# A change to a kernel

A Trainium2 kernel in raw Bass. Each change is traced through the code before it is run; then its result is given, and at the end why.

## The inputs

From the reference program:

~~~python
kernel_name = 'mk_adaln_d4_jaxref_r8_7a2975'
~~~

The reference program's inputs, by name, type and shape:

~~~text
L0_attn_x: float32 [8, 256, 128]
L0_attn_W_qkv: float32 [128, 384]
L0_attn_b_qkv: float32 [384]
L0_attn_W_out: float32 [128, 128]
L0_attn_b_out: float32 [128]
L0_ffn_norm1_w: float32 [128]
L0_ffn_norm2_w: float32 [128]
L0_ffn_Wq: float32 [128, 128]
L0_ffn_Wdkv: float32 [64, 128]
L0_ffn_Wuk: float32 [128, 64]
L0_ffn_Wuv: float32 [128, 64]
L0_ffn_Wo: float32 [128, 128]
L0_ffn_ln_g: float32 [64]
L0_ffn_ln_b: float32 [64]
L0_ffn_gate_w: float32 [4, 128]
L0_ffn_gate_b: float32 [4]
L0_ffn_W1: float32 [4, 512, 128]
L0_ffn_b1: float32 [4, 512]
L0_ffn_W2: float32 [4, 128, 512]
L0_ffn_b2: float32 [4, 128]
L0_c: float32 [8, 128]
L0_wmod: float32 [128, 768]
L1_attn_Wq: float32 [128, 128]
L1_attn_bq: float32 [128]
L1_attn_Wk: float32 [128, 128]
L1_attn_bk: float32 [128]
L1_attn_Wv: float32 [128, 128]
L1_attn_bv: float32 [128]
L1_attn_Wo: float32 [128, 128]
L1_attn_bo: float32 [128]
L1_attn_entropy_ema: float32 [16]
L1_attn_entropy_threshold: float32 [16]
L1_ffn_router_w: float32 [32, 128]
L1_ffn_router_bias: float32 [32]
L1_ffn_gate_w: float32 [32, 128, 128]
L1_ffn_up_w: float32 [32, 128, 128]
L1_ffn_down_w: float32 [32, 128, 128]
L1_ffn_sgate_w: float32 [512, 128]
L1_ffn_sup_w: float32 [512, 128]
L1_ffn_sdown_w: float32 [128, 512]
L1_c: float32 [8, 128]
L1_wmod: float32 [128, 768]
L2_attn_wq: float32 [128, 128]
L2_attn_bq: float32 [128]
L2_attn_wk: float32 [128, 128]
L2_attn_bk: float32 [128]
L2_attn_wv: float32 [128, 128]
L2_attn_bv: float32 [128]
L2_attn_wo: float32 [128, 128]
L2_attn_bo: float32 [128]
L2_ffn_proj: float32 [128, 16]
L2_ffn_C1: float32 [16, 64]
L2_ffn_Win1: float32 [129, 64]
L2_ffn_Wout1: float32 [512, 64]
L2_ffn_C2: float32 [16, 64]
L2_ffn_Win2: float32 [513, 64]
L2_ffn_Wout2: float32 [128, 64]
L2_c: float32 [8, 128]
L2_wmod: float32 [128, 768]
L3_attn_ln_gamma: float32 [128]
L3_attn_ln_beta: float32 [128]
L3_attn_w_qkv: float32 [128, 3072]
L3_attn_w_out: float32 [1024, 128]
L3_ffn_gate_w: float32 [1, 128, 8]
L3_ffn_experts: float32 [8, 128, 128]
L3_c: float32 [8, 128]
L3_wmod: float32 [128, 768]
~~~

## The kernel

This version passes the check below. Parts that the changes do not touch are left out, as marked.

~~~python
import numpy as np
from contextlib import ExitStack
import concourse.bass as bass
from concourse import mybir
F32 = mybir.dt.float32
BF16 = mybir.dt.bfloat16
I32 = mybir.dt.int32
ALU = mybir.AluOpType
ACT = mybir.ActivationFunctionType
AX = mybir.AxisListType
P = 128
B, S, D = 8, 256, 128
T = S // P
H = 16
HD = D // H
HPG = 2
NG = H // HPG
PARTS = 3
# ... lines 19 to 24 left out
E0, C0 = 4, 4
E1, TOP1, SH1 = 32, 4, 4
EA = E1 + SH1
DOWN_AT = 3 * D + 2 * E1 + 2 * EA * P
E2, R2, O2 = 16, 64, 4
E3 = 8
M3 = S // E3
ROUNDS3 = 8
# ... lines 33 to 49 left out
PHASES = ["l0_attn", "l0_ffn", "l1_attn", "l1_ffn", "l2_attn", "l2_ffn", "l3_attn", "l3_ffn", "l3_out"]
WEIGHED = PHASES[:-1]
PAIRS = B // 2
PASSES = {**dict.fromkeys(PHASES, B), "l1_ffn": PAIRS, "l2_ffn": PAIRS, "l3_ffn": 1, "l3_out": PAIRS}
# ... lines 54 to 78 left out
class Signal:
    def __init__(self, sem, per, passes=PASSES, before=0):
        self.sem, self.per = sem, per
        self.base = {}
        total = before
        for ph in PHASES:
            self.base[ph] = total
# ... lines 86 to 92 stand in the diff
RUNS = {"l0_attn": (0, 2 * B), "l2_attn": (2 * B, B)}
MODS = {"l0_attn": 0, "l1_attn": 6, "l2_attn": 8}
# ... lines 95 to 101 left out
GROUP = H // 2
PV_COLS = 32
COL_GROUPS = P // PV_COLS
PV_STEP = COL_GROUPS * PV_COLS + HD + 1
ROUNDS = GROUP // COL_GROUPS
# ... lines 107 to 119 left out
    def __init__(self, sem, per, first=0):
        self.sem, self.per, self.first = sem, per, first
    def __call__(self, m, n):
        return (m - self.first) * self.per + n
def adaln_program(nc, x_in, c_in, const_in, ali_in, weights_in, out):
    ctx = ExitStack()
    with ctx:
        def sb(name, shape, dt=F32):
            return ctx.enter_context(nc.sbuf_tensor(name, shape, dt))
        def signal(name, **per):
            return Signal(ctx.enter_context(nc.semaphore(name)), per)
        def wide_signal(name, **per):
            return Signal(ctx.enter_context(nc.semaphore(name)), per, ONCE)
# ... lines 133 to 139 left out
        def C(name, rows=P):
            at, n = consts_at[name]
            return const[0:rows, at:at + n]
        places = {ph: offsets(COLUMNS[ph]) for ph in WEIGHED}
        region = [sb(f"weights{i}", [P, max(places[ph][1] for ph in WEIGHED[i::2])]) for i in range(2)]
        def W(ph, name, rows=P):
            at, n = places[ph][0][name]
            return region[WEIGHED.index(ph) % 2][0:rows, at:at + n]
        silu_c = sb("silu_c", [P, 4 * B])
        silu_b = sb("silu_b", [P, P])
        ones = sb("ones", [P, P])
        identb = sb("identb", [P, P], BF16)
# ... lines 152 to 168 left out
        gap = sb("gap", [P, 1])
# ... lines 170 to 178 left out
        kT = sb("kT", [P, NG3, S])
# ... lines 180 to 187 left out
        O = sb("O", [P, T, H * HD3])
        big = sb("big", [P, ROWS1, S])
        small = [sb(f"small{i}", [P, T * E1]) for i in range(10)]
# ... lines 191 to 216 left out
        masks3 = sb("masks3", [P, T, B, E3])
        gates_all = V[:, 0, :].rearrange("p (b d) -> p b d", b=B)
        N16 = B * T
        def rows(first, n):
            return big[:, first:first + n, :].rearrange("p r k -> p (r k)")
        feats = big[:, 0:B, :]
        normed = rows(8, 8).rearrange("p (j d) -> p j d", d=D)
        silu_8 = rows(16, 4).rearrange("p (b n) -> p b n", b=B)
# ... lines 225 to 229 left out
        one, total = rows(29, 1)[:, 0:N16], rows(29, 1)[:, N16:2 * N16]
        top8 = rows(29, 1)[:, 128:256].rearrange("p (j e) -> p j e", e=8)
        weights_all = rows(30, 2).rearrange("p (j e) -> p j e", e=E1)
        ranks_gate, ranks_z = big[:, 20:28, :], big[0:R2, 8:16, :]
        pair_feat = O[:, 0, 0:2 * S]
        pair_sum = O[:, 1, 0:2 * S].rearrange("p (j d) -> p j d", d=D)
        pair_weight = O[:, 0, 512:640].rearrange("p (j e) -> p j e", e=E1)
        pair_rank2 = O[R2:2 * R2, 0, 512:1024]
        colmax = sb("colmax", [P, T * B * E3])
# ... lines 239 to 244 stand in the diff
        staging = rows(16, 16)
        v_room = [staging[:, 1224 * i:1224 * (i + 1)] for i in range(3)] + [kT[:].rearrange("p g n -> p (g n)")[:, 0:1224]]
# ... lines 247 to 311 left out
        heads = dict.fromkeys(attn, H)
# ... lines 313 to 316 left out
        x_loaded, c_loaded, const_loaded, silu_done, masks_ready, stored = map(
            once, ("x_loaded", "c_loaded", "const_loaded", "silu_done", "masks_ready", "stored"))
        fixed_ready = once("fixed_ready")
        loaded = [once(f"weights_loaded_{ph}") for ph in WEIGHED]
# ... lines 321 to 328 stand in the diff
        wide_ready = wide_signal("wide_ready", **dict.fromkeys(wide, PAIRS))
        wide_turned = wide_signal("wide_turned", **dict.fromkeys(wide, PAIRS))
# ... lines 331 to 337 stand in the diff
        proj_psum = signal("proj_psum", **n_proj)
        qkv_ready = signal("qkv_ready", **n_qkv)
# ... lines 340 to 343 left out
        max_ready = signal("max_ready", **heads)
        probs_ready = signal("probs_ready", **heads)
# ... lines 346 to 352 stand in the diff
            tally(n, 1) for n in ("norm_var", "norm_rstd", "normed_ready", "norm_turned", "norm_feat"))
        qk_psum, qk_taken, value_psum, value_taken, parts_split = (
# ... lines 355 to 381 left out
        front_rstd = signal("front_rstd", **n_front_norm)
        front_ready = signal("front_ready", **n_front_turn)
# ... lines 384 to 392 stand in the diff
        keep_exp, keep_exped, keep_count = once("keep_exp"), once("keep_exped"), once("keep_count")
        down_loaded, sign_done = once("down_loaded"), once("sign_done")
        keys_taken, guess_ready = (signal(n, l1_attn=1) for n in ("keys_taken", "guess_ready"))
        guess_psum = signal("guess_psum", l1_attn=4)
# ... lines 397 to 403 stand in the diff
        bisect_step = signal("bisect_step", l1_attn=SEARCH_STEPS * BISECT_RAISES)
# ... lines 405 to 411 left out
        z_psum = Signal(ctx.enter_context(nc.semaphore("z_psum")), {"l2_ffn": 1}, before=PAIRS)
        z_ready = signal("z_ready", l2_ffn=1)
# ... lines 414 to 419 stand in the diff
        scaled = signal("scaled", l3_attn=H)
# ... lines 421 to 424 left out
        def both(row):
            return row.unsqueeze(1).to_broadcast([P, T, row.shape[1]])
# ... lines 427 to 444 left out
        def expand_half(queue, m, u):
            for i in range(HPG):
                for slot, of in enumerate(SLOTS):
                    to = slice(64 * i + HD * slot, 64 * i + HD * slot + HD)
                    at = slice((2 * i + u) * HD * HALF, (2 * i + u + 1) * HD * HALF)
                    queue.dma_start(stacks[m % STACKS][to, u * HALF:(u + 1) * HALF], pair_of(m, at, *of)).then_inc(stack_in[u].sem, 16)
# ... lines 451 to 477 left out
        def _(sp):
# ... lines 479 to 483 left out
            sp.dma_start(silu_c[:], c_in).then_inc(c_loaded, 16)
            sp.dma_start(const[:], const_in).then_inc(const_loaded, 16)
            sp.wait_ge(masks_ready, 6)
            sp.dma_start(future[64:P, :], future[0:64, :]).then_inc(masks_ready, 16)
            sp.dma_start(future_t[0:64, :], future_t[64:P, :]).then_inc(masks_ready, 16)
            sp.wait_ge(stacks_clear, 1)
            stage = staging.rearrange("p (g side n) -> p g side n", side=2, n=S)
            for i in range(HPG):
                at = 64 * i + STACK_ROWS
                sp.dma_start(stage[at:at + ALI_ROWS], ali_in[i].rearrange("r (g side n) -> r g side n", side=2, n=S)).then_inc(ali_loaded, 16)
            for i in range(HPG):
                sp.dma_start(stage[64 * i + MAX_ROW:64 * i + FULL_ROWS, :, 1, :], ones_f).then_inc(ali_loaded, 16)
            def expand_l1(b, ph="l1_attn"):
                sp.wait_ge(parts_ready.sem, parts_ready(ph, b, 1))
                for u in range(2):
                    if b:
                        sp.wait_ge(scores_psum.sem, scores_psum(ph, b - 1, (u + 1) * H // 2))
                    for i in range(HPG):
                        for slot, of in enumerate(SLOTS):
                            to = slice(64 * i + HD * slot, 64 * i + HD * slot + HD)
                            at = slice((2 * i + u) * HD * HALF, (2 * i + u + 1) * HD * HALF)
                            sp.dma_start(stack[to, u * HALF:(u + 1) * HALF], pair(at, *of)).then_inc(stacked[u].sem, 16)
            def expand_piped(ph):
                first, many = RUNS[ph]
                if ph == "l2_attn":
                    sp.wait_ge(stacks_clear, 8)
                    for st in stacks:
                        for i in range(HPG):
                            sp.dma_start(st[64 * i + MAX_ROW:64 * i + FULL_ROWS, :, 1, :], ones_h).then_inc(ali_loaded, 16)
                    sp.wait_ge(ali_loaded, 16 * HPG * (2 + STACKS))
                else:
                    sp.wait_ge(stacks_clear, 4)
                for m in range(first, first + many):
                    sp.wait_ge(parts_split.sem, parts_split(m, 1))
                    if B <= m < B + STACKS:
                        sp.wait_ge(turned_psum.sem, turned_psum(m - STACKS, NU))
                        for i in range(HPG):
                            at = 64 * i + STACK_ROWS
                            sp.dma_start(stacks[m % STACKS][at:at + ALI_ROWS, :, 0, :], no_bias).then_inc(bias_gone, 16)
                    for u in range(2 if m > first else 1):
                        if m > first:
                            sp.wait_ge(stack_in[u].sem, stack_in[u](m, 0))
                        if m >= first + STACKS:
                            sp.wait_ge(turned_psum.sem, turned_psum(m - STACKS, 3 * u + 3))
                        expand_half(sp, m, u)
            load(1)
            for i, ph in enumerate(WEIGHED):
                if 1 <= i < len(WEIGHED) - 1:
                    sp.wait_ge(pass_done.sem, pass_done(ph, 0, 1))
                    if ph == "l1_ffn":
                        n = places[ph][1]
                        sp.dma_start(region[i % 2][:, DOWN_AT:n], weights_in[ph][:, DOWN_AT:n]).then_inc(down_loaded, 16)
                    load(i + 1)
                if ph in RUNS:
                    expand_piped(ph)
# ... lines 539 to 547 stand in the diff
            nc.gpsimd.memset(future[:], 0.0).then_inc(masks_ready, 1)
            nc.gpsimd.memset(future_t[:], 0.0).then_inc(masks_ready, 1)
            pool.wait_ge(masks_ready, 3)
            nc.gpsimd.affine_select(out=identb[:], in_=identb[:], compare_op=ALU.not_equal, fill=1.0, base=0,
                                    pattern=[[-1, P]], channel_multiplier=1).then_inc(masks_ready, 1)
            nc.gpsimd.affine_select(out=future[:], in_=future[:], compare_op=ALU.is_ge, fill=MASKED, base=0,
                                    pattern=[[-1, P]], channel_multiplier=1).then_inc(masks_ready, 1)
            nc.gpsimd.affine_select(out=future_t[:], in_=future_t[:], compare_op=ALU.is_ge, fill=MASKED, base=0,
# ... lines 556 to 560 left out
            def l3_scale(h, ph="l3_attn"):
# ... lines 562 to 565 left out
                nc.gpsimd.tensor_tensor(row, row, rinv[:, h % H, :].unsqueeze(2).to_broadcast([P, T, S]), ALU.mult).then_inc(scaled.sem, 1)
            def l3_rope_sum(n, j, ph="l3_attn"):
# ... lines 568 to 571 left out
                to = (queries3, keys3)[j][:, n % SLOTS3, :]
                nc.gpsimd.tensor_tensor(to, turns3[j][0], turns3[j][1], ALU.add).then_inc(qkv_ready.sem, 1)
# ... lines 574 to 596 left out
            def split_max(m, u):
# ... lines 598 to 602 left out
                to = nmax_parts[u].rearrange("p (t i r a) -> p t i r a", t=T, i=HPG, r=PARTS)
# ... lines 604 to 621 left out
            def prepare_piped(ph):
                if ph == "l0_attn":
                    pool.wait_ge(stacks_clear, 4)
                for i in range(2):
                    for t in range(T):
                        link(nc.gpsimd.memset(v_padded[i][t][:, 0:H * PV_COLS], 0.0))
                        for u in range(2):
                            at = u * GROUP * PV_COLS
                            to = v_padded[i][t][:, at:at + ROUNDS * PV_STEP].rearrange("p (i c) -> p i c", i=ROUNDS)[:, :, HD:HD + COL_GROUPS * PV_COLS]
# ... lines 631 to 695 left out
            def guess(b, ph="l1_attn"):
                value, step = guesses[b % 3][:, 0, :], guesses[b % 3][:, 1, :]
# ... lines 698 to 708 left out
            def start_ends(b, ph="l1_attn"):
                at, step = b % 2, guesses[b % 3][:, 1, :]
# ... lines 711 to 781 left out
            for ph in WEIGHED:
# ... lines 783 to 795 left out
                if ph == "l3_ffn":
                    pool.wait_ge(routes_ready, 1)
                    nc.gpsimd.partition_all_reduce(colmax[:], routes[:].rearrange("p t b e -> p (t b e)"), P,
                                                   bass.bass_isa.ReduceOp.max).then_inc(sink_max, 1)
        @block.tensor
        def _(pe):
            mm = nc.tensor.matmul
# ... lines 803 to 817 stand in the diff
                        last = nc.tensor.transpose(pb[2 + u][:, i * P:(i + 1) * P], normed[:, 4 * u + i, :], C("ident"))
                    last.then_inc(wide_turned.sem, 1)
                n = W(ph, logits).shape[1]
                for u in range(PAIRS):
                    pe.wait_ge(wide_feat.sem, wide_feat(ph, 0, u + 1))
                    for j in range(4 * u, 4 * u + 4):
                        last = mm(pb[1][:, j * n:(j + 1) * n], feats[:, j // T, j % T * P:(j % T + 1) * P], W(ph, logits),
                                  start=True, stop=True)
                last.then_inc(wide_logits.sem, 1)
            def mod_piped(ph):
                pe.wait_ge(pass_done.sem, pass_done(ph, 0, 1))
                layer = PHASES.index(ph) // 2
# ... lines 830 to 839 left out
            def mod_ffn(ph="l0_ffn"):
# ... lines 841 to 848 left out
                nc.tensor.transpose(pb[7][0:64, 3 * P:4 * P], W(ph, "lnb"), C("ident")).then_inc(mod_psum, 1)
# ... lines 850 to 911 left out
            def turn_max(m, u):
# ... lines 913 to 931 left out
                rows = PARTS * GROUP
# ... lines 933 to 943 left out
                    last = nc.tensor.transpose(pb[6][:, t * P:(t + 1) * P], xb[:, t, :], C("ident"))
# ... lines 945 to 963 left out
                    last = nc.tensor.transpose(pb[6][0:64, t * P:(t + 1) * P], front_n[:, t, 0:64], C("ident"))
# ... lines 965 to 991 left out
                        last = nc.tensor.transpose(pb[7][:, at:at + P], o_rows[u][:, t * P:(t + 1) * P], C("ident"))
# ... lines 993 to 996 left out
                    last = nc.tensor.transpose(pb[7][:, t * P:(t + 1) * P], o_tokens[:, t * D:(t + 1) * D], C("ident"))
# ... lines 998 to 1008 left out
                    last = nc.tensor.transpose(pb[7][:, t * P:(t + 1) * P], nb[:, t, :], C("ident"))
# ... lines 1010 to 1102 left out
            def l1_modulation(ph="l1_attn"):
                pe.wait_ge(pass_done.sem, pass_done(ph, 0, 1))
                layer = PHASES.index(ph) // 2
# ... lines 1106 to 1120 left out
                    last = nc.tensor.transpose(pb[0][:, t * P:(t + 1) * P], xb[:, t, :], C("ident"))
# ... lines 1122 to 1135 left out
                    last = nc.tensor.transpose(pb[5][:, t * P:(t + 1) * P], compact[:, 1, t * P:(t + 1) * P], C("ident"))
# ... lines 1137 to 1179 left out
                        last = nc.tensor.transpose(pb[6 + h % 2][:, at], row_of(b, 2 * h + t)[:, k * P:(k + 1) * P], C("ident"))
                last.then_inc(probsT_psum.sem, 1)
            def l1_weigh(b, h, ph="l1_attn"):
# ... lines 1183 to 1187 left out
                wide = HD + 1
# ... lines 1189 to 1203 left out
                    last = nc.tensor.transpose(pb[5][:, t * P:(t + 1) * P], tokens1[:, t, :], C("ident"))
# ... lines 1205 to 1262 left out
            def l1_ffn(p, ph="l1_ffn"):
# ... lines 1264 to 1287 left out
                        last = nc.tensor.transpose(pb[2 + u][0:E2, i * P:(i + 1) * P], mix[:, 4 * u + i, :], C("ident"))
# ... lines 1289 to 1300 left out
            def l2_ffn(p, following, ph="l2_ffn"):
# ... lines 1302 to 1316 left out
                mm(pb[7][:, 0:3 * D], silu_b[:], W(ph, "wmod"), start=True, stop=True).then_inc(front_mod.sem, 1)
# ... lines 1318 to 1322 left out
                    last = nc.tensor.transpose(pb[7][:, t * P:(t + 1) * P], front_n[:, t, :], C("ident"))
# ... lines 1324 to 1380 left out
            def l3_project_out(b, t, ph="l3_attn"):
# ... lines 1382 to 1387 left out
                if t == T - 1:
                    last.then_inc(out_psum.sem, 1)
            def l3_attn(ph="l3_attn"):
                pe.wait_ge(pass_done.sem, pass_done(ph, 0, 0))
# ... lines 1392 to 1414 left out
            def l3_route():
                for r in range(ROUNDS3):
                    pe.wait_ge(sink_next, r + 1)
                    for t in range(T):
                        last = mm(pb[0][:, 0:B * E3], ones[:], routes[:, t].rearrange("p b e -> p (b e)"), start=t == 0, stop=t == T - 1)
                    last.then_inc(sink_sum, 1)
                pe.wait_ge(sink_next, ROUNDS3 + 1)
                for t in range(T):
                    last = nc.tensor.transpose(pb[1][0:B * E3, t * P:(t + 1) * P], routes[:, t].rearrange("p b e -> p (b e)"), C("ident"))
                last.then_inc(sink_sum, 1)
                pe.wait_ge(sink_next, ROUNDS3 + 2)
                n = B * E3
# ... lines 1427 to 1442 stand in the diff
            pe.wait_ge(loaded[0], 16)
# ... lines 1444 to 1448 left out
            wide_front("l1_ffn", "router")
# ... lines 1450 to 1458 left out
            with pe.Fori(0, PAIRS - 1) as p:
                l2_ffn(p, p + 1)
            l2_ffn(PAIRS - 1, None)
            pe.wait_ge(loaded[6], 16)
            l3_attn()
# ... lines 1464 to 1471 stand in the diff
            count = [0]
            def step(ins):
                count[0] += 1
                ins.then_inc(dve_step.sem, 1)
            def settle(ph, b):
                dve.wait_ge(dve_step.sem, dve_step(ph, b, count[0]))
            def settle_apart(ph, b):
                settle(ph, b)
# ... lines 1480 to 1489 left out
            def front_row(ph, b):
                front_count[0] = 0
                if b == 0:
                    dve.wait_ge(pass_done.sem, pass_done(ph, 0, 0))
# ... lines 1494 to 1497 left out
                layer = PHASES.index(ph) // 2
                V_.tensor_copy(silu_b[:], silu_c[:, bass.ds(b + layer * B, 1)].to_broadcast([P, P])).then_inc(front_silu.sem, 1)
# ... lines 1500 to 1511 left out
            def front_modulate(ph, b):
                dve.wait_ge(front_feat.sem, front_feat(ph, b, 1))
                shift, scale, gate = (mod3[:, j * D:(j + 1) * D] for j in range(3))
# ... lines 1515 to 1526 left out
            def wide_step_of(ins):
                wide_count[0] += 1
                ins.then_inc(wide_step, 1)
            def wide_settle():
                dve.wait_ge(wide_step, wide_count[0])
# ... lines 1532 to 1538 stand in the diff
                wide_step_of(V_.memset(gap[:], 0.0))
                for j in range(N16):
                    wide_step_of(V_.bn_aggr(wide_moments[:, j, :], wide_stats[:, j, :]))
                wide_settle()
                V_.tensor_scalar(wide_var, wide_moments[:, :, 1], LN_EPS, None, ALU.add).then_inc(wide_var_ready.sem, 1)
# ... lines 1544 to 1549 stand in the diff
                    if j % 4 == 3:
                        last.then_inc(wide_ready.sem, 1)
            def wide_gates(ph):
                dve.wait_ge(wide_mod.sem, wide_mod(ph, 0, 2))
                half = lambda v, u: v[:, u * 4 * D:(u + 1) * 4 * D]
                for u in range(2):
                    wide_step_of(V_.tensor_scalar(half(gate_mag, u), pb[6 + u][:], -1.0, 0.25, ALU.mult, ALU.max))
                    wide_step_of(V_.tensor_scalar(half(gate_two, u), pb[6 + u][:], 0.0, 2.0, ALU.is_ge, ALU.mult))
                wide_settle()
                for u in range(2):
                    wide_step_of(V_.tensor_tensor(half(gate_mag, u), pb[6 + u][:], half(gate_mag, u), ALU.max))
                wide_settle()
                wide_step_of(V_.scalar_tensor_tensor(gates_all, gate_two.rearrange("p (b d) -> p b d", b=B), 1.0,
                                                     gate_mag.rearrange("p (b d) -> p b d", b=B), ALU.subtract, ALU.mult))
# ... lines 1564 to 1573 left out
            def take_pair(ph, p):
                V_.tensor_copy(pair_feat.rearrange("p (r k) -> p r k", r=2), big[:, bass.ds(p * 2, 2), :]).then_inc(pair_ready.sem, 1)
# ... lines 1576 to 1642 left out
                    dve.wait_ge(pass_done.sem, pass_done("l0_ffn", (m - H_RING) % B, 2))
# ... lines 1644 to 1737 left out
            def mod_piped(ph):
                layer = PHASES.index(ph) // 2
# ... lines 1740 to 1764 left out
            def max_piped(m, k):
# ... lines 1766 to 1770 left out
                to = nmax_t[:, t, h0:h0 + 1024 // n].rearrange("p (a i) -> p i a", i=HPG)
# ... lines 1772 to 1779 left out
            def values_piped(m):
# ... lines 1781 to 1786 left out
                for t in range(T):
                    for u in range(2):
                        at = u * GROUP * PV_COLS
                        to = v_padded[m % 2][t][:, at:at + ROUNDS * PV_STEP].rearrange("p (i c) -> p i c", i=ROUNDS)[:, :, 0:COL_GROUPS * PV_COLS]
                        to = to.rearrange("p i (a c) -> p i a c", a=COL_GROUPS)[:, :, :, 0:HD]
# ... lines 1792 to 1797 left out
            def tokens_piped(m):
# ... lines 1799 to 1803 left out
                for i in range(ROUNDS):
                    to = o_tokens.rearrange("p (x i a d) -> p x i a d", i=ROUNDS, a=COL_GROUPS, d=HD)[:, :, i]
# ... lines 1806 to 1884 left out
                def then(ins):
                    n[0] += 1
                    ins.then_inc(keep_count, 1)
                    dve.wait_ge(keep_count, n[0])
# ... lines 1889 to 1919 left out
                def then(ins, it):
                    raised[0] += 1
                    ins.then_inc(bisect_step.sem, 1)
                    dve.wait_ge(bisect_step.sem, bisect_step(ph, b, raised[0]) + it * BISECT_RAISES)
# ... lines 1924 to 1971 left out
            def l1_modulation(ph="l1_attn"):
                layer = PHASES.index(ph) // 2
# ... lines 1974 to 2132 left out
            def weighed(b, ph="l1_attn"):
# ... lines 2134 to 2136 left out
                wide = H * (HD + 1)
# ... lines 2138 to 2288 left out
            def take_pair_first(ph):
                dve.wait_ge(wide_feat.sem, wide_feat(ph, 0, 1))
                V_.tensor_copy(pair_feat.rearrange("p (r k) -> p r k", r=2), feats[:, 0:2, :]).then_inc(pair_ready.sem, 1)
            def l1_ffn(p, following, ph="l1_ffn"):
# ... lines 2293 to 2328 left out
            def end_pair(ph, p):
                settle(ph, p)
                step(V_.tensor_tensor(by_row(pair_sum), by_row(pair_sum), pair_gates(p), ALU.mult))
                settle(ph, p)
                V_.tensor_tensor(pair_rows(p), pair_rows(p), pair_sum, ALU.add).then_inc(pass_done.sem, 1)
                assert count[0] == DVE_STEPS[ph], f"NSTEPS main {ph} {count[0]}"
# ... lines 2335 to 2417 left out
            def l2_ffn(p, following, ph="l2_ffn"):
# ... lines 2419 to 2449 left out
            def l3_max(h, ph="l3_attn"):
# ... lines 2451 to 2453 left out
                V_.tensor_reduce(nmax[:, h % H, :], tiles(pb[h % 3][:]), AX.X, ALU.max, negate=True).then_inc(max_ready.sem, 1)
# ... lines 2455 to 2465 left out
            def l3_end(b, ph="l3_attn"):
                dve.wait_ge(out_psum.sem, out_psum(ph, b, 1))
                if b:
                    dve.wait_ge(pass_done.sem, pass_done(ph, b, 0))
                V_.tensor_copy(sum_b[:], tiles(pb[7][:, S:S + T * D])).then_inc(out_taken.sem, 1)
                dve.wait_ge(out_taken.sem, out_taken(ph, b, 1))
# ... lines 2472 to 2474 left out
                V_.tensor_tensor(row, row, sum_b[:], ALU.add).then_inc(pass_done.sem, 1)
# ... lines 2476 to 2506 left out
            def l3_ffn(ph="l3_ffn"):
                wide_front(ph)
# ... lines 2509 to 2515 stand in the diff
                n = [0]
                def then(ins):
                    n[0] += 1
                    ins.then_inc(sink_step, 1)
                    dve.wait_ge(sink_step, n[0])
                over_t = lambda v: v.unsqueeze(1).to_broadcast([P, T, B * E3])
                cols = routes[:].rearrange("p t b e -> p t (b e)")
                rows = routes[:].rearrange("p t b e -> p (t b) e")
                cs = colsum[:].rearrange("p b e -> p (b e)")
                over_e = lambda v: v.unsqueeze(2).to_broadcast([P, T * B, E3])
                dve.wait_ge(routes_ready, 1)
                dve.wait_ge(sink_max, 1)
                then(V_.tensor_tensor(cs, colmax[:, 0:B * E3], colmax[:, B * E3:], ALU.max))
# ... lines 2529 to 2534 stand in the diff
                    then(V_.tensor_reduce(rowsum3[:], rows, AX.X, ALU.add))
                    then(V_.reciprocal(best[:], rowsum3[:]))
                    V_.tensor_tensor(rows, rows, over_e(best[:]), ALU.mult).then_inc(sink_next, 1)
                R = B * E3
                gate, work, key, strict, seen, same, run, one = (qT[0:R, i, :] for i in range(8))
                top = small[9][0:R, 0:M3]
                dve.wait_ge(sink_sum, ROUNDS3 + 1)
# ... lines 2542 to 2558 left out
                then(V_.tensor_scalar(strict, strict, float(E3), -float(E3), ALU.mult, ALU.add))
                V_.scalar_tensor_tensor(key, strict, C("expert1", R), same, ALU.add, ALU.mult).then_inc(sink_next, 1)
                dve.wait_ge(sink_sum, ROUNDS3 + 2)
                keys = masks3[:].rearrange("p t b e -> p (t b) e")
                won = colmax[:].rearrange("p (r e) -> p r e", e=E3)
# ... lines 2564 to 2597 stand in the diff
            dve.wait_ge(fixed_ready, 3)
            link(V_.memset(ones_f, 1.0))
# ... lines 2600 to 2604 left out
            V_.memset(gap[:], 0.0).then_inc(pass_done.sem, 1)
# ... lines 2606 to 2618 left out
            with dve.Fori(0, PAIRS - 1) as p:
                l2_ffn(p, p + 1)
            l2_ffn(PAIRS - 1, None)
            dve.wait_ge(loaded[6], 16)
            l3_attn()
# ... lines 2624 to 2633 stand in the diff
                act.wait_ge(wide_scaled.sem, wide_scaled(ph, 0, 1))
                for u in range(PAIRS):
                    act.wait_ge(wide_turned.sem, wide_turned(ph, 0, u + 1))
                    for i in range(2):
                        b = 2 * u + i
                        last = nc.scalar.activation(feats[:, b, :], pb[2 + u][:, i * S:(i + 1) * S], ACT.Identity,
                                                    bias=shift_8[:, b:b + 1], scale=scale_8[:, b:b + 1])
# ... lines 2641 to 2663 left out
            def take_normed(m):
# ... lines 2665 to 2668 left out
                if is_ffn(m):
                    bias, scale = zero_n, norm1_n
                else:
                    bias, scale = shift_n[:, b:b + 1], scale_n[:, b:b + 1]
                nc.scalar.activation(feat_ring[:, m % FEATS, :], pb[6][:, 0:S], ACT.Identity, bias=bias, scale=scale).then_inc(norm_feat.sem, 1)
            def take_latent(m):
# ... lines 2675 to 2677 left out
                nc.scalar.activation(latent_ring[0:64, m % FEATS, :], pb[6][0:64, 0:S], ACT.Identity,
                                     bias=latent_shift, scale=latent_scale).then_inc(latent_feat.sem, 1)
            def take_post(m):
                act.wait_ge(post_turned.sem, post_turned(m, 1))
                if is_ffn(m - 1):
                    act.wait_ge(rise_psum.sem, rise_psum(m - 1, 2 * E0))
                nc.scalar.activation(next_feat[:], pb[7][:, 0:S], ACT.Identity, bias=zero_n, scale=norm2_n).then_inc(post_feat.sem, 1)
            def relu(m, e, ph="l0_ffn"):
# ... lines 2686 to 2689 left out
                for u in range(2):
                    act.wait_ge(rise_psum.sem, rise_psum(m, 2 * e + u + 1))
                    for c in range(2):
                        at = e * C0 + 2 * u + c
                        last = nc.scalar.activation(hid[:, e % 2, 2 * u + c, :], pb[2 * (e % 2) + u][:, c * S:(c + 1) * S], ACT.Relu,
                                                    bias=W(ph, "b1")[:, at:at + 1])
# ... lines 2696 to 2739 left out
            def l1_exps(b, h, ph="l1_attn"):
# ... lines 2741 to 2744 left out
                for t in range(T):
                    last = nc.scalar.activation(row_of(b, h * T + t), bank[:, t * S:(t + 1) * S], ACT.Exp,
                                                bias=nmax[:, h, t:t + 1], accum_out=sums_of(b)[:, h, t:t + 1])
# ... lines 2748 to 2839 left out
            def l1_ffn(p, ph="l1_ffn"):
# ... lines 2841 to 2854 left out
            def l2_ffn(p, ph="l2_ffn"):
                act.wait_ge(z_psum.sem, z_psum(ph, p, 0))
                for c in range(O2):
                    act.wait_ge(hid_psum.sem, hid_psum(ph, p, c + 1))
                    nc.scalar.activation(gelus(c), pb[2 + c][:], ACT.Gelu).then_inc(hid_ready.sem, 1)
# ... lines 2860 to 2865 left out
            def l3_exps(h, ph="l3_attn"):
# ... lines 2867 to 2870 left out
                for t in range(T):
                    last = nc.scalar.activation(probs3[h % SLOTS3][:, t * S:(t + 1) * S], pb[h % 3][:, t * S:(t + 1) * S], ACT.Exp,
                                                bias=nmax[:, h % H, t:t + 1], accum_out=rowsum[:, h % H, t:t + 1])
# ... lines 2874 to 2887 left out
            def l3_take_weighed(n, ph="l3_attn"):
                b, g = of3(n)
                act.wait_ge(pv_done.sem, pv_done(ph, b, g + 1))
                if g == 0 and b >= 2:
                    act.wait_ge(out_psum.sem, out_psum(ph, b - 2, 1))
                nc.scalar.activation(feats3[b % 2][:, g, :], pb[6][:, 0:S], ACT.Copy).then_inc(o_feat.sem, 1)
            def l3_attn(ph="l3_attn"):
                l3_take_modulation(0)
                l3_take_front(0)
                for n in range(0, N3 + 3):
# ... lines 2898 to 2908 left out
                        l3_exps(2 * n + 1)
                    if there(n - 1):
# ... lines 2911 to 2916 stand in the diff
            l1_attn()
            l1_front()
            with act.Fori(0, PAIRS) as p:
                l1_ffn(p)
            piped("l2_attn")
            l2_front()
            with act.Fori(0, PAIRS) as p:
# ... lines 2924 to 2929 stand in the diff
    out["first"] = np.tile(np.arange(E0, 0, -1.0), (P, 1))
    out["order8"] = np.tile(np.arange(LEFT), (P, 1))
    k = np.arange(1, E2 + 1)
    out["karange"], out["kinv"] = np.tile(k, (P, 1)), np.tile(1.0 / k, (P, 1))
    out["expert1"] = (row % E3 + 1)[:, None]
# ... lines 2935 to 3014 left out
    for i, ph in enumerate(WEIGHED):
# ... lines 3016 to 3039 left out
    for ph in WEIGHED:
# ... lines 3041 to 3047 left out
~~~

## The check

Each version is built for the chip and then run in the instruction-level simulator with its race detector on. The run must end, and the outputs must be finite and agree with the reference within bounds. A version can fail by a data race, a semaphore race, a deadlock, NaN or inf, wrong values, a read of memory that it has not written, or a refusal by the build. The simulator fills memory that was never written with NaN and refuses most reads of bytes that still belong to an earlier tile.

## Change 1, to the kernel above

~~~diff
--- before.py
+++ after.py
@@ -86,7 +86,7 @@
             total += per.get(ph, 0) * passes[ph]
     def __call__(self, ph, b, n):
         return b * self.per[ph] + (self.base[ph] + n)
-DVE_STEPS = {"l1_ffn": 4, "l2_ffn": 3, "l3_attn": 1, "l3_out": 36}
+DVE_STEPS = {"l1_ffn": 4, "l2_ffn": 3, "l3_attn": 1}
 FRONT_STEPS = {"l3_attn": 24}
 N3 = B * NG3
 PIPED = {"l0_attn": 0, "l0_ffn": B, "l2_attn": 2 * B}
@@ -239,6 +239,12 @@
         colsum = sb("colsum", [P, B, E3])
         rowsum3 = sb("rowsum3", [P, T * B])
         best = sb("best", [P, T * B])
+        gates_col, mag_col, two_col = (small[1][:, i * B:(i + 1) * B] for i in range(3))
+        no_shift, numbers = small[1][:, 24:25], small[1][:, 32:32 + E3]
+        winner = small[0][:, 0:N16 // 2].bitcast(BF16)
+        masked = [rows(8 + 2 * e, 2) for e in range(E3)]
+        gated = [kT[:, 4 + 2 * i:6 + 2 * i, :].rearrange("p g n -> p (g n)") for i in range(2)]
+        OUT_BANKS3 = (6, 7, 0, 1)
         ps = ctx.enter_context(nc.psum_tensor("bank", [P, 8, 512], F32))
         pb = [ps[:, i, :] for i in range(8)]
         stacks = [stack] + [halves(big[:, 8 * i:8 * i + 8, :]).rearrange("p (g side) n -> p g side n", side=2) for i in range(2)]
@@ -321,8 +327,8 @@
         pass_done = signal("pass_done", **every)
         wide = ("l1_ffn", "l2_ffn", "l3_ffn")
         wide_step = once("wide_step")
-        wide_silu = wide_signal("wide_silu", **dict.fromkeys(wide, 1))
-        wide_mod = wide_signal("wide_mod", **dict.fromkeys(wide, 2))
+        wide_silu = wide_signal("wide_silu", l1_ffn=1, l2_ffn=1)
+        wide_mod = wide_signal("wide_mod", l1_ffn=2, l2_ffn=2, l3_ffn=1)
         n_wide_norm = {"l1_ffn": 1, "l2_ffn": 2, "l3_ffn": 1}
         wide_var_ready = wide_signal("wide_var_ready", **n_wide_norm)
         wide_rstd_ready = wide_signal("wide_rstd_ready", **n_wide_norm)
@@ -331,7 +337,7 @@
         wide_scaled = wide_signal("wide_scaled", **dict.fromkeys(wide, 1))
         wide_feat = wide_signal("wide_feat", **dict.fromkeys(wide, PAIRS))
         wide_logits = wide_signal("wide_logits", **dict.fromkeys(wide, 1))
-        pair_ready = signal("pair_ready", l1_ffn=1, l2_ffn=1, l3_out=1)
+        pair_ready = signal("pair_ready", l1_ffn=1, l2_ffn=1)
         tok_ready = signal("tok_ready", **n_turn)
         turned = signal("turned", **n_turn)
         feat_ready = signal("feat_ready", **n_turn)
@@ -346,7 +352,7 @@
         probsT_psum = signal("probsT_psum", **heads)
         probsT_ready = signal("probsT_ready", **heads)
         pv_done = signal("pv_done", **pairs)
-        out_psum = signal("out_psum", l1_attn=1, l2_ffn=1, l3_attn=1)
+        out_psum = signal("out_psum", l1_attn=1, l2_ffn=1, l3_attn=1, l3_out=1)
         silu_spread, mod_psum, mod_taken, pad_clear, link_dve, link_pool = map(
             once, ("silu_spread", "mod_psum", "mod_taken", "pad_clear", "link_dve", "link_pool"))
         norm_var, norm_rstd, normed_ready, norm_turned, norm_feat = (
@@ -384,9 +390,9 @@
         front_turned = signal("front_turned", **n_front_turn)
         front_feat = signal("front_feat", l1_attn=1, l3_attn=2)
         hid_psum = signal("hid_psum", l1_ffn=EA, l2_ffn=O2)
-        hid_ready = signal("hid_ready", l0_ffn=E0 * 2, l1_ffn=EA, l2_ffn=O2)
+        hid_ready = signal("hid_ready", l0_ffn=E0 * 2, l1_ffn=EA, l2_ffn=O2, l3_out=E3)
         silu_g = signal("silu_g", l1_ffn=EA)
-        expert_psum = signal("expert_psum", l0_ffn=E0, l1_ffn=EA, l3_out=2)
+        expert_psum = signal("expert_psum", l0_ffn=E0, l1_ffn=EA, l3_out=E3)
         expert_used = signal("expert_used", l0_ffn=E0, l1_ffn=EA)
         relu_done = Tally(hid_ready.sem, 2 * E0, B)
         fall_psum, fall_used = (Tally(n.sem, E0, B) for n in (expert_psum, expert_used))
@@ -397,7 +403,7 @@
         guess_taken = signal("guess_taken", l1_attn=3)
         start_asked, start_ready, ends_ready, over_ready = (
             signal(n, l1_attn=1) for n in ("start_asked", "start_ready", "ends_ready", "over_ready"))
-        out_taken = signal("out_taken", l1_attn=1, l3_attn=1)
+        out_taken = signal("out_taken", l1_attn=1, l3_attn=1, l3_out=1)
         cand_ready, marked_ready = (signal(n, l1_attn=GROUPS) for n in ("cand_ready", "marked_ready"))
         mid_ready = signal("mid_ready", l1_attn=QUICK_STEPS)
         counts_act = signal("counts_act", l1_attn=QUICK_STEPS)
@@ -414,6 +420,7 @@
         rope_ready = signal("rope_ready", l3_attn=2 * NG3)
         v_psum = signal("v_psum", l3_attn=NG3)
         v_ready = signal("v_ready", l3_attn=NG3)
+        masked_ready, masked_used, gated_ready, rows_psum = hid_ready, expert_psum, out_taken, out_psum
         routes_ready = once("routes_ready")
         sink_max, sink_next, sink_sum, sink_step = map(once, ("sink_max", "sink_next", "sink_sum", "sink_step"))
         rinv_ready = signal("rinv_ready", l3_attn=NG3)
@@ -539,9 +546,10 @@
                 if ph == "l1_attn":
                     for b in range(B):
                         expand_l1(b)
-            sp.wait_ge(pass_done.sem, sum(PASSES.values()) + 1)
-            sp.dma_start(out.rearrange("b (t p) d -> p (b t) d", p=P), x[:]).then_inc(stored, 16)
-            sp.wait_ge(stored, 16)
+            for u in range(PAIRS):
+                sp.wait_ge(pass_done.sem, pass_done("l3_out", u, 2))
+                sp.dma_start(out[2 * u:2 * u + 2].rearrange("b (t p) d -> p (b t) d", p=P), x[:, 2 * T * u:2 * T * (u + 1), :]).then_inc(stored, 16)
+            sp.wait_ge(stored, 16 * PAIRS)
         @block.gpsimd
         def _(pool):
             nc.gpsimd.memset(identb[:], 0.0).then_inc(masks_ready, 1)
@@ -803,15 +811,16 @@
             def wide_front(ph, logits):
                 pe.wait_ge(pass_done.sem, pass_done(ph, 0, 1))
                 layer = PHASES.index(ph) // 2
-                for j in range(2):
+                for j in range(3 if ph == "l3_ffn" else 2):
                     last = mm(pb[0][:, j * B:(j + 1) * B], W(ph, "wmod")[:, j * D:(j + 1) * D],
                               silu_c[:, layer * B:(layer + 1) * B], start=True, stop=True)
                 last.then_inc(wide_mod.sem, 1)
-                pe.wait_ge(wide_silu.sem, wide_silu(ph, 0, 1))
-                for b in range(B):
-                    last = mm(pb[6 + b // 4][:, b % 4 * D:(b % 4 + 1) * D], silu_8[:, b, :], W(ph, "wmod")[:, 2 * D:3 * D],
-                              start=True, stop=True)
-                last.then_inc(wide_mod.sem, 1)
+                if ph != "l3_ffn":
+                    pe.wait_ge(wide_silu.sem, wide_silu(ph, 0, 1))
+                    for b in range(B):
+                        last = mm(pb[6 + b // 4][:, b % 4 * D:(b % 4 + 1) * D], silu_8[:, b, :], W(ph, "wmod")[:, 2 * D:3 * D],
+                                  start=True, stop=True)
+                    last.then_inc(wide_mod.sem, 1)
                 for u in range(PAIRS):
                     pe.wait_ge(wide_ready.sem, wide_ready(ph, 0, u + 1))
                     for i in range(4):
@@ -1427,16 +1436,30 @@
                 for t in range(T):
                     last = nc.tensor.transpose(pb[0][:, t * n:(t + 1) * n], qT[0:n, 2, t * P:(t + 1) * P], C("ident", n)[:, 0:n])
                 last.then_inc(sink_sum, 1)
-            def l3_out(p, ph="l3_out"):
-                pe.wait_ge(pair_ready.sem, pair_ready(ph, p, 1))
-                for r in range(2):
-                    if r:
-                        pe.wait_ge(pass_done.sem, pass_done(ph, p, 1))
-                    for t in range(T):
-                        for j in range(2):
-                            last = mm(pb[4 * r + 2 * t + j][:], pair_feat[:, (r * T + t) * P:(r * T + t + 1) * P],
-                                      W("l3_ffn", "experts")[:, j * 512:(j + 1) * 512], start=True, stop=True)
-                    last.then_inc(expert_psum.sem, 1)
+            def l3_products(u):
+                for e in range(E3):
+                    pe.wait_ge(masked_ready.sem, masked_ready("l3_out", u, e + 1))
+                    mm(pb[OUT_BANKS3[u]][:], W("l3_ffn", "experts")[:, e * D:(e + 1) * D], masked[e], start=e == 0,
+                       stop=e == E3 - 1).then_inc(masked_used.sem, 1)
+            def l3_back(u):
+                pe.wait_ge(gated_ready.sem, gated_ready("l3_out", u, 1))
+                for j in range(2 * T):
+                    last = nc.tensor.transpose(pb[2 + u][:, j * P:(j + 1) * P], gated[u % 2][:, j * P:(j + 1) * P], C("ident"))
+                last.then_inc(rows_psum.sem, 1)
+            def l3_out():
+                pe.wait_ge(sink_next, ROUNDS3 + 3)
+                for u in range(PAIRS):
+                    for i in range(2):
+                        for t in range(T):
+                            j = t * B + 2 * u + i
+                            last = mm(pb[2 + u][:, (i * T + t) * P:(i * T + t + 1) * P], winner[:, j:j + 1].to_broadcast([P, P]), identb[:],
+                                      start=True, stop=True)
+                    last.then_inc(sink_sum, 1)
+                l3_products(0)
+                for u in range(1, PAIRS):
+                    l3_products(u)
+                    l3_back(u - 1)
+                l3_back(PAIRS - 1)
             pe.wait_ge(masks_ready, 6 + 2 * 16)
             pe.wait_ge(const_loaded, 16)
             pe.wait_ge(fixed_ready, 3)
@@ -1464,8 +1487,7 @@
             pe.wait_ge(loaded[7], 16)
             wide_front("l3_ffn", "gate")
             l3_route()
-            with pe.Fori(0, PAIRS) as p:
-                l3_out(p)
+            l3_out()
         @block.vector
         def _(dve):
             V_ = nc.vector
@@ -1532,7 +1554,10 @@
             def wide_front(ph):
                 dve.wait_ge(pass_done.sem, pass_done(ph, 0, 1))
                 layer = PHASES.index(ph) // 2
-                V_.tensor_copy(silu_8, silu_c[:, layer * B:(layer + 1) * B].unsqueeze(2).to_broadcast([P, B, P])).then_inc(wide_silu.sem, 1)
+                if ph == "l3_ffn":
+                    wide_step_of(V_.memset(no_shift, 0.0))
+                else:
+                    V_.tensor_copy(silu_8, silu_c[:, layer * B:(layer + 1) * B].unsqueeze(2).to_broadcast([P, B, P])).then_inc(wide_silu.sem, 1)
                 for j in range(N16):
                     wide_step_of(V_.bn_stats(wide_stats[:, j, :], x[:, j, :]))
                 wide_settle()
@@ -1544,6 +1569,13 @@
                 dve.wait_ge(wide_mod.sem, wide_mod(ph, 0, 1))
                 wide_step_of(V_.tensor_copy(shift_8, pb[0][:, 0:B]))
                 V_.tensor_scalar(scale_8, pb[0][:, B:2 * B], 1.0, None, ALU.add).then_inc(wide_scaled.sem, 1)
+                if ph == "l3_ffn":
+                    wide_step_of(V_.tensor_scalar(mag_col, pb[0][:, 2 * B:3 * B], -1.0, 0.25, ALU.mult, ALU.max))
+                    wide_step_of(V_.tensor_scalar(two_col, pb[0][:, 2 * B:3 * B], 0.0, 2.0, ALU.is_ge, ALU.mult))
+                    wide_settle()
+                    wide_step_of(V_.tensor_tensor(mag_col, pb[0][:, 2 * B:3 * B], mag_col, ALU.max))
+                    wide_settle()
+                    wide_step_of(V_.scalar_tensor_tensor(gates_col, two_col, 1.0, mag_col, ALU.subtract, ALU.mult))
                 dve.wait_ge(wide_rstd_ready.sem, wide_rstd_ready(ph, 0, 1))
                 for j in range(N16):
                     last = V_.tensor_scalar(normed[:, j, :], x[:, j, :], wide_moments[:, j, 0:1], wide_rstd[:, j:j + 1], ALU.subtract, ALU.mult)
@@ -2509,7 +2541,6 @@
                 dve.wait_ge(wide_logits.sem, wide_logits(ph, 0, 1))
                 V_.tensor_scalar(routes[:].rearrange("p t b e -> p b t e"), pb[1][:, 0:N16 * E3].rearrange("p (b t e) -> p b t e", b=B, t=T),
                                  CLIP3, None, ALU.max).then_inc(routes_ready, 1)
-                wide_gates(ph)
                 wide_settle()
                 V_.memset(gap[:], 0.0).then_inc(pass_done.sem, 1)
             def l3_route():
@@ -2529,6 +2560,8 @@
                 then(V_.reciprocal(colmax[:, 0:B * E3], cs))
                 V_.tensor_tensor(cols, cols, over_t(colmax[:, 0:B * E3]), ALU.mult).then_inc(sink_next, 1)
                 for r in range(ROUNDS3):
+                    n[0] += 1
+                    V_.memset(numbers[:, r:r + 1], r + 1.0).then_inc(sink_step, 1)
                     dve.wait_ge(sink_sum, r + 1)
                     then(V_.reciprocal(cs, pb[0][:, 0:B * E3]))
                     then(V_.tensor_tensor(cols, cols, over_t(cs), ALU.mult))
@@ -2564,34 +2597,30 @@
                 then(V_.tensor_copy(masks3[:].rearrange("p t b e -> p (t b e)"), pb[0][:, 0:T * R]))
                 then(V_.tensor_reduce(best[:], keys, AX.X, ALU.max))
                 then(V_.tensor_tensor(won, keys, over_e(best[:]), ALU.is_equal))
-                then(V_.tensor_scalar(keys, keys, 0.0, None, ALU.is_gt))
-                then(V_.tensor_tensor(won, won, keys, ALU.mult))
-                then(V_.tensor_scalar(rows, rows, 0.5, None, ALU.is_gt))
-                then(V_.tensor_tensor(keys, won, rows, ALU.mult))
-            def l3_out(p, following, ph="l3_out"):
-                count[0] = 0
-                dve.wait_ge(pass_done.sem, pass_done(ph, p, 1))
-                step(V_.memset(gap[:], 0.0))
-                chosen = small[0][:, 0:2 * T * E3].rearrange("p (t b e) -> p t b e", t=T, b=2)
-                step(V_.tensor_copy(chosen, masks3[:, :, bass.ds(p * 2, 2), :]))
-                settle(ph, p)
-                for r in range(2):
-                    dve.wait_ge(expert_psum.sem, expert_psum(ph, p, r + 1))
-                    for e in range(E3):
-                        for t in range(T):
-                            o = pb[4 * r + 2 * t + e // 4][:, e % 4 * D:(e % 4 + 1) * D]
-                            w, to = chosen[:, t, r, e:e + 1], pair_sum[:, r * T + t, :]
-                            if e == 0:
-                                step(V_.tensor_scalar(to, o, w, None, ALU.mult))
-                            else:
-                                step(V_.scalar_tensor_tensor(to, o, w, to, ALU.mult, ALU.add))
-                        settle(ph, p)
-                    if r == 0:
-                        dve.wait_ge(expert_psum.sem, expert_psum(ph, p, 2))
-                        step(V_.memset(gap[:], 0.0))
-                        if following is not None:
-                            take_pair(ph, following)
-                end_pair(ph, p)
+                then(V_.scalar_tensor_tensor(won, keys, 0.0, won, ALU.is_gt, ALU.mult))
+                then(V_.scalar_tensor_tensor(won, rows, 0.5, won, ALU.is_gt, ALU.mult))
+                then(V_.tensor_tensor(won, won, numbers.unsqueeze(1).to_broadcast([P, N16, E3]), ALU.mult))
+                then(V_.tensor_reduce(best[:], won, AX.X, ALU.add))
+                V_.tensor_copy(winner, best[:]).then_inc(sink_next, 1)
+            def l3_masked(u):
+                dve.wait_ge(sink_sum, ROUNDS3 + 3 + u)
+                of_pair = feats[:, 2 * u:2 * u + 2, :].rearrange("p b k -> p (b k)")
+                for e in range(E3):
+                    if u:
+                        dve.wait_ge(masked_used.sem, masked_used("l3_out", u - 1, e + 1))
+                    V_.scalar_tensor_tensor(masked[e], pb[2 + u][:], e + 1.0, of_pair, ALU.is_equal, ALU.mult).then_inc(masked_ready.sem, 1)
+            def l3_add(u):
+                dve.wait_ge(rows_psum.sem, rows_psum("l3_out", u, 1))
+                of_pair = x[:, 2 * T * u:2 * T * (u + 1), :]
+                V_.tensor_tensor(of_pair, of_pair, pb[2 + u].rearrange("p (j d) -> p j d", d=D), ALU.add).then_inc(pass_done.sem, 1)
+            def l3_out():
+                l3_masked(0)
+                l3_masked(1)
+                l3_masked(2)
+                l3_add(0)
+                l3_masked(3)
+                for u in range(1, PAIRS):
+                    l3_add(u)
             V_.memset(ones[:], 1.0).then_inc(fixed_ready, 1)
             V_.memset(ones_e[:], 1.0).then_inc(fixed_ready, 1)
             V_.memset(minus_half[:], -0.5).then_inc(fixed_ready, 1)
@@ -2624,10 +2653,7 @@
             dve.wait_ge(loaded[7], 16)
             l3_ffn()
             l3_route()
-            take_pair_first("l3_ffn")
-            with dve.Fori(0, PAIRS - 1) as p:
-                l3_out(p, p + 1)
-            l3_out(PAIRS - 1, None)
+            l3_out()
         @block.scalar
         def _(act):
             def wide_front(ph):
@@ -2911,6 +2937,14 @@
                         l3_take_probsT(2 * n - 1)
                     if there(n - 2):
                         l3_take_weighed(n - 2)
+            def l3_gate(u):
+                act.wait_ge(masked_used.sem, masked_used("l3_out", u, E3))
+                if u >= 2:
+                    act.wait_ge(rows_psum.sem, rows_psum("l3_out", u - 2, 1))
+                for i in range(2):
+                    last = nc.scalar.activation(gated[u % 2][:, i * S:(i + 1) * S], pb[OUT_BANKS3[u]][:, i * S:(i + 1) * S], ACT.Identity,
+                                                bias=no_shift, scale=gates_col[:, 2 * u + i:2 * u + i + 1])
+                last.then_inc(gated_ready.sem, 1)
             act.wait_ge(c_loaded, 16)
             nc.scalar.activation(silu_c[:], silu_c[:], ACT.Silu).then_inc(silu_done, 1)
             piped("l0_attn")
@@ -2924,6 +2958,8 @@
                 l2_ffn(p)
             l3_attn()
             wide_front("l3_ffn")
+            for u in range(PAIRS):
+                l3_gate(u)
 def shape_constants():
     out = {"ident": np.eye(P)}
     row = np.arange(P)
~~~

### Trace

1. Hunks in order.
- `DVE_STEPS` loses `l3_out`.
- New views: `gates_col`, `mag_col`, `two_col`, `no_shift`, `numbers` in `small[1]`; `winner` in `small[0]`; `masked` in `big`; `gated` in `kT`; banks (6, 7, 0, 1).
- Signals: `wide_silu` and `wide_mod` counts, `pair_ready`, `out_psum`, `hid_ready`, `expert_psum`, `out_taken`; four aliases.
- SP stores `x` by pair, 16 each.
- PE `wide_front`: for l3 a third product in `pb[0]` and no gate banks.
- PE `l3_out`: broadcast, products, transposes back.
- DVE: `no_shift` memset, gate columns, `wide_gates` dropped, `numbers` memsets, new route tail, `l3_masked`, `l3_add`.
- ACT: `l3_gate`.

2. View sizes. `small[i]` has T*E1 = 64 columns; the new ones are 0:8, 8:16, 16:24, 24:25 and 32:40, all disjoint. `winner` is 8 fp32 columns seen as 16 bf16, one per (t, b). `masked[e]` is rows 8+2e and 9+2e, so rows 8 to 23 of `big`, each [128, 512]. `feats` is rows 0 to 7 and is not overlapped. `gated` needs groups 4 to 7 of `kT`. Two heads per group (`l3_exps(2*n+1)`) and H = 16 give NG3 = 8, so it fits.

3. Can earlier owners of those bytes still be active? `normed` (rows 8 to 15) was read by the PE transposes, which precede the logits; DVE waits `wide_logits` before routing. Rows 16 to 19 held `silu_8`, unused in l3 now. Attention use of `kT` precedes `pass_done("l3_ffn",0,1)`. Lines 191-229 and 2542-2558 may name other `small` or `big` views and are left out; no printed line of the l3 route uses `small[0]` or `small[1]` before the new code.

4. Does `sink_next` line up? One before the loop, eight in the loop, one with `key`: 10 = ROUNDS3+2. The `winner` copy makes 11, and PE waits ROUNDS3+3 = 11. `sink_sum`: 8, then 9, then 10; the four broadcasts give 11 to 14, and `l3_masked(u)` waits 11+u. They agree.

5. `sink_step`: each round adds one to `n[0]` and one increment from the `numbers` memset, ahead of `then(V_.reciprocal(cs, ...))`, whose wait covers both. Rounds 0, 3 and 7 write columns 0, 3 and 7 with 1, 4 and 8. All eight columns are written and waited on before the product with `numbers`.

6. Gate columns. PE j = 2 writes `pb[0][:, 16:24]` before the single `wide_mod` increment; DVE waits count 1. Values are max(-x, 0.25), then max with x, then (two - 1) times that, with `wide_settle` at both dependencies. The formula matches `wide_gates`. Could PE overwrite bank 0 during these reads? The next PE write to bank 0 is the route, after `sink_next` 1, which follows the final `wide_settle`. Between them PE writes banks 2 to 5 and 1 only. For l1 and l2, `wide_mod` is still raised twice.

7. Route tail. `(keys > 0) * won`, then `(rows > 0.5) * won`, equals the old mask. Can a token have two winners? `key` carries `C("expert1")`, which is distinct per expert, so a positive maximum is single. Times `numbers` and summed gives 0 or e+1, exact in bf16. Each operation before the `winner` copy is fenced by `then`; `best` is read by `is_equal` before being rewritten.

8. Broadcast. Stationary `winner[:, j:j+1].to_broadcast([P, P])`, moving `identb`: out[m, n] = winner[n, j] on every partition. Both operands are bf16 and PSUM is fp32. The Trainium skill puts the output on PSUM and at most 512 columns; this is 128. For u = 1, i = 1, t = 0: j = 3, columns 256 to 383 of bank 3. `feats` flattened places batch 3, tile 0 at the same columns. Banks 2 to 5 were last read by ACT for `feats`, and PE waited `wide_feat` for all four pairs.

9. Signals by value. `masked_ready("l3_out", u, e+1)` is base + 8u + e + 1; DVE raises eight per pair in order. Base sums 64 + 4·EA + 16, matching the printed per-pass counts. `expert_psum` keeps the base it had and gets eight per pair from PE. `hid_ready` and `out_taken` change raising engine (ACT to DVE, DVE to ACT). Can increments mix? All l2 `hid_ready` raises precede l3_attn, and all `l3_end` raises precede `pass_done` for l3_ffn, on which everything here depends. No mixing.

10. Products. `masked[e]` = (number == e+1) * features: one PSUM and one SBUF input, legal on VectorE. Reuse: pair 1 expert 0 waits `masked_used` of pair 0 count 1, so PE has read it. The product is [out feature, 512 tokens] with K = input feature, a full bank. `start` only at e = 0, with no other matmul interposed into that bank. Bank 6 and 7 users ended with l3_attn; bank 0 was read into `masks3` and bank 1 during the route, before `winner`.

11. `l3_gate(u)` waits count 8 of pair u, so its bank is complete; PE is then in another bank. Pair 2 rewrites `gated[0]` after `rows_psum` of pair 0, raised by the transposes that read it. `no_shift` and `gates_col` reached SBUF before the `wide_settle` preceding `pass_done`, ahead of `masked_ready`.

12. `l3_back(u)` overwrites bank 2+u. Has DVE stopped reading it? `gated_ready(u)` follows `masked_used(u, 8)`, which follows the eighth `masked_ready(u)`. Yes. Column j = i*T+t matches `x` row 2Tu + j.

13. Deadlock check. DVE runs masked 0, 1, 2, add 0, masked 3, add 1 to 3. PE runs products 0, products 1, back 0, products 2, back 1, products 3, back 2, back 3. Masked 2 needs products 1; add 0 needs back 0, which needs gate 0 only; masked 3 needs products 2, after back 0. Gate 2 needs back 0. No cycle.

14. Stores. Base + 1 means all earlier phases are done; `l3_add(u)` makes base + 2 + u, exactly SP's wait. Later adds touch other `x` rows. The only `stored` wait is for all 64, so the Trainium skill's warning about partial DMA counts does not bite.

15. Weighing. No fault was found. The riskiest new access is the transpose into bank 2+u after DVE compared from it; `pe.wait_ge(gated_ready.sem, gated_ready("l3_out", u, 1))` closes it. What remains is unseen aliasing of `small[1]` and builder acceptance of a step-0 stationary operand. The forecast is a pass.

Verdict before the run: it passes the check (chance of passing: 83 in 100).

### Result

The version passed the check. It also gave the right result on a Trainium2 chip.

## Why change 1 passed

A near version deadlocked:

~~~text
DeadlockException: Deadlock detected!
simulate(): machine quiescent with 69 timeline(s) still parked — deadlock:
  core 0 I-10827: parked on SemWait { wait: SyncWait { sync_type: semaphore, id: 117, ant_name: Some("wide_silu"), wait_mode: sem_ge_imm, wait_value: Some(1), wait_reg: None }, receive_overhead_ns: 29 }
  core 0 I-22823: parked on SemWait { wait: SyncWait { sync_type: semaphore, id: 124, ant_name: Some("wide_feat"), wait_mode: sem_ge_imm, wait_value: Some(1), wait_reg: None }, receive_overhead_ns: 7 }
[cut]
~~~

From that version to this one:

~~~diff
--- before.py
+++ after.py
@@ -1554,5 +1554,9 @@
             def wide_front(ph):
                 dve.wait_ge(pass_done.sem, pass_done(ph, 0, 1))
-                wide_step_of(V_.memset(no_shift, 0.0))
+                layer = PHASES.index(ph) // 2
+                if ph == "l3_ffn":
+                    wide_step_of(V_.memset(no_shift, 0.0))
+                else:
+                    V_.tensor_copy(silu_8, silu_c[:, layer * B:(layer + 1) * B].unsqueeze(2).to_broadcast([P, B, P])).then_inc(wide_silu.sem, 1)
                 for j in range(N16):
                     wide_step_of(V_.bn_stats(wide_stats[:, j, :], x[:, j, :]))
@@ -1566,10 +1570,11 @@
                 wide_step_of(V_.tensor_copy(shift_8, pb[0][:, 0:B]))
                 V_.tensor_scalar(scale_8, pb[0][:, B:2 * B], 1.0, None, ALU.add).then_inc(wide_scaled.sem, 1)
-                wide_step_of(V_.tensor_scalar(mag_col, pb[0][:, 2 * B:3 * B], -1.0, 0.25, ALU.mult, ALU.max))
-                wide_step_of(V_.tensor_scalar(two_col, pb[0][:, 2 * B:3 * B], 0.0, 2.0, ALU.is_ge, ALU.mult))
-                wide_settle()
-                wide_step_of(V_.tensor_tensor(mag_col, pb[0][:, 2 * B:3 * B], mag_col, ALU.max))
-                wide_settle()
-                wide_step_of(V_.scalar_tensor_tensor(gates_col, two_col, 1.0, mag_col, ALU.subtract, ALU.mult))
+                if ph == "l3_ffn":
+                    wide_step_of(V_.tensor_scalar(mag_col, pb[0][:, 2 * B:3 * B], -1.0, 0.25, ALU.mult, ALU.max))
+                    wide_step_of(V_.tensor_scalar(two_col, pb[0][:, 2 * B:3 * B], 0.0, 2.0, ALU.is_ge, ALU.mult))
+                    wide_settle()
+                    wide_step_of(V_.tensor_tensor(mag_col, pb[0][:, 2 * B:3 * B], mag_col, ALU.max))
+                    wide_settle()
+                    wide_step_of(V_.scalar_tensor_tensor(gates_col, two_col, 1.0, mag_col, ALU.subtract, ALU.mult))
                 dve.wait_ge(wide_rstd_ready.sem, wide_rstd_ready(ph, 0, 1))
                 for j in range(N16):
~~~

The easiest place to break is `wide_front`, which l1_ffn, l2_ffn and l3_ffn share. PE now skips the gate products into banks 6 and 7 for l3 alone: under `if ph != "l3_ffn":` it still does `pe.wait_ge(wide_silu.sem, wide_silu(ph, 0, 1))` for l1 and l2. The DVE side must split the same way, and does: only l3 takes `wide_step_of(V_.memset(no_shift, 0.0))`, while the `else` keeps the `silu_8` copy with `.then_inc(wide_silu.sem, 1)`. The new table `l1_ffn=1, l2_ffn=1` agrees with both sides.

The near version ran the `no_shift` memset in every phase and had no `silu_8` copy, the only printed line that raises `wide_silu`. Its message fits: I-10827 is parked on `wide_silu` at value 1, which is base 0 plus 1, the l1_ffn wait. PE, the only printed waiter, stops there before its transposes, so `wide_turned` never rises, ACT makes no `feats`, and `wide_feat` stays at 0. I-22823, parked on `wide_feat` at 1, is likely DVE in `take_pair_first`; the message does not name the engine.

The rule, from the code: a phase that waits for its own raises of a signal, as l1_ffn does for `wide_silu`, needs a line that makes them in that phase. Past this point, the counts of the l3 chain agree, and both the simulator and the chip gave the right result.

The trace in hindsight. The forecast was right. Steps 4, 9, 12 and 13 carried it by matching counts and finding no cycle. The shared-front risk was barely touched: step 6 checked that "`wide_mod` is still raised twice" for l1 and l2, but no step checked that DVE still raises `wide_silu` there, which is what broke the near version.

Step 13 is false in "back 0, which needs gate 0 only": `l3_products(1)` precedes `l3_back(0)` on PE, so back 0 also needs pair 1's eight `masked_ready` raises. They come from `l3_masked(1)`, before add 0, so there is still no cycle. Step 3 is too wide in calling lines 191-229 left out: lines 217 to 224, from `masks3` to `silu_8`, are printed.

Steps 3, 7 and 10 rested partly on left-out lines. The pass settles, for this program, the doubts over `small[1]` aliasing and the step-0 stationary operand.

To carry over. When one phase of a helper shared by several phases and engines is specialised, check for each remaining phase that the engine raising a semaphore took the same branch as the engine waiting on it.
